# A change to a kernel

A Trainium2 kernel in raw Bass. Each change is traced through the code before it is run; then its result is given, and at the end why.

## The inputs

The reference program's inputs, by name, type and shape:

~~~text
L0_attn_x: float32 [16, 256, 128]
L0_attn_wq: float32 [16, 64, 128]
L0_attn_wk: float32 [16, 64, 128]
L0_attn_wv: float32 [16, 64, 128]
L0_attn_wo: float32 [128, 1024]
L0_ffn_w1: float32 [8, 128, 64]
L0_ffn_b1: float32 [8, 64]
L0_ffn_w2: float32 [8, 64, 128]
L0_ffn_b2: float32 [8, 128]
L0_ffn_centroids: float32 [8, 128]
L0_ffn_w_route: float32 [8, 128]
L1_attn_in_proj_w: float32 [644, 128]
L1_attn_out_proj_w: float32 [128, 256]
L1_attn_A_log: float32 [4]
L1_attn_dt_bias: float32 [4]
L1_attn_Dparam: float32 [4]
L1_attn_ln_w: float32 [256]
L1_attn_ln_b: float32 [256]
L1_attn_ni_w: float32 [128]
L1_attn_ni_b: float32 [128]
L1_attn_no_w: float32 [128]
L1_attn_no_b: float32 [128]
L1_ffn_Wqkv: float32 [6, 128, 3072]
L1_ffn_q_scale: float32 [6, 64]
L1_ffn_k_scale: float32 [6, 64]
L1_ffn_Wo: float32 [6, 1024, 128]
L1_ffn_ln_g: float32 [6, 128]
L1_ffn_ln_b: float32 [6, 128]
L1_ffn_W1: float32 [6, 128, 682]
L1_ffn_b1: float32 [6, 682]
L1_ffn_W2: float32 [6, 341, 128]
L1_ffn_b2: float32 [6, 128]
~~~

## The kernel

This version passes the check below. Parts that the changes do not touch are left out, as marked.

~~~python
from contextlib import ExitStack
import numpy as np
import concourse.bass as bass
from concourse import mybir
F32 = mybir.dt.float32
BF16 = mybir.dt.bfloat16
I32 = mybir.dt.int32
ALU = mybir.AluOpType
ACT = mybir.ActivationFunctionType
AX = mybir.AxisListType
P = 128
D = 128
NB = 16
S = 256
T = S // P
H = 16
# ... lines 17 to 19 left out
NE = 8
# ... lines 21 to 24 left out
FI = int(D * 4 * 2 / 3)
# ... lines 26 to 36 left out
def program(nc, a, out):
    ctx = ExitStack()
    with ctx:
# ... lines 40 to 43 left out
        bank = {n: ctx.enter_context(nc.psum_tensor(n, [P, 512], F32))
# ... lines 45 to 48 left out
        ov = [bank["ov0"], bank["ov1"]]
        x = sb("x", [P, NB * T, D])
        y = sb("y", [P, NB * T, D])
# ... lines 52 to 60 left out
        w_o = sb("w_o", [P, 8, D])
        w_moe1 = sb("w_moe1", [P, EH])
        w_moe2 = sb("w_moe2", [P, 4, D])
        b_moe1 = sb("b_moe1", [1, EH])
        b_moe2 = sb("b_moe2", [NE, D])
        route = sb("route", [P, 2 * NE])
        cent = sb("cent", [NE, D])
        w_in = sb("w_in", [P, 2 * DI + 2 * NS + SH])
        w_out = sb("w_out", [P, 2, D])
        ni = sb("ni", [P, 2])
        lnw = sb("lnw", [P, 2, 2])
        now = sb("now", [P, 2, D])
# ... lines 73 to 77 left out
        w_f2 = sb("w_f2", [P, 3, D])
        b_f1 = sb("b_f1", [P, DEPTH, 6])
        b_f2 = sb("b_f2", [P, DEPTH, D])
        tabs = sb("tabs", [P, 4, T, DH])
        cur = sb("cur", [P, T, D])
        mid = sb("mid", [P, T, D])
        xn = sb("xn", [P, T, D])
        xn2 = sb("xn2", [P, T, D])
        xt = sb("xt", [P, S])
        xt2 = sb("xt2", [P, S])
# ... lines 88 to 100 left out
        ot = sb("ot", [P, 8, S])
        hid = sb("hid", [P, 3, S])
        raw = sb("raw", [P, 2, 512])
        xm = sb("xm", [P, T, D])
# ... lines 105 to 110 left out
        gate_t = sb("gate_t", [NE, S])
# ... lines 112 to 121 left out
        ot2 = ot[:, :, :].rearrange("p t n -> p (t n)")
# ... lines 123 to 167 left out
        core = "scores max_done exp_done pt_tr pt_done pv_done o_done o_tr ot_done wo_done state_done "
        A = signals("a_", core + "mean_done xnorm_done xn_done tr_x xt_done xt_now qkt_done qk_done qk_moved tr_v v_done "
                    "route_ps sumsq_in sumsq gate_in gate_exp lg_done gate_tr gatet_done moe_h moe_gelu moe_gated moe_tr "
                    "moet_done link_p link_a alink_p")
        C = signals("c_", "mean0 rstd0 mean1 rstd1 mean2 rstd2 mean3 rstd3 xn_done tr_x xt_done zx bcd bct zx_out bcd_out "
                    "bct_out sq_out dt_in dt_exp soft lb_done cums lrow arg_done dec1 dec_done g_ps gm_done guard_ps "
                    "gmx_done flag_tr flag_out scan_ok y_ps y_out yn_done yn_tr yt_done o_ps x_done link_f link_b alink_f alink_b")
        B = signals("b_", core + "cur_in tr_x xt_done proj sq_done ssq_done ssum_done raw_done r_done rot_cos rot_sin rot_sum rot_done "
# ... lines 176 to 179 left out
        def W2_LOADS():
# ... lines 181 to 189 left out
            yield now[:, 0, :], a["no_w"].rearrange("(a n) -> a n", a=1).broadcast_to((P, D))
            yield now[:, 1, :], a["no_b"].rearrange("(a n) -> a n", a=1).broadcast_to((P, D))
# ... lines 192 to 201 left out
            yield b_f2[:, :, :], a["b_f2"].rearrange("(a l) n -> a l n", a=1).broadcast_to((P, DEPTH, D))
# ... lines 203 to 205 left out
        def exact_scan(pool, par):
            with nc.allow_non_contiguous_dma("rare path"):
# ... lines 208 to 221 left out
                with pool.Fori(0, S // STEPS) as n:
                    at = n * STEPS
                    for i in range(STEPS):
                        moved(pool.dma_start(e_bc[:, i:i + 1, :],
                                             d_bcd[bass.ds(at + i, 1), 0:2 * NS].unsqueeze(0).broadcast_to((P, 1, 2 * NS))))
                    for hh in range(2):
                        for e in range(2):
                            h = 2 * hh + e
                            moved(pool.dma_start(e_dec[64 * e:64 * e + 64, :, hh],
                                                 d_dec[bass.ds(at, STEPS), h].unsqueeze(0).broadcast_to((64, STEPS))))
                        moved(pool.dma_start(e_x[:, hh, :], d_x[bass.ds(at, STEPS), P * hh:P * hh + P].rearrange("s p -> p s")))
                    for i in range(STEPS):
                        for hh in range(2):
# ... lines 235 to 237 left out
                            did(pool.tensor_tensor(hs, hs, e_t[:, :], ALU.add))
# ... lines 239 to 241 left out
                            while w >= 1:
                                dst = e_t[:, 0:w] if w > 1 else e_y[:, hh, i:i + 1]
                                did(pool.tensor_tensor(dst, e_t[:, 0:w], e_t[:, w:2 * w], ALU.add))
                                w //= 2
                    for hh in range(2):
                        moved(pool.dma_start(d_y[bass.ds(at, STEPS), P * hh:P * hh + P].rearrange("s p -> p s"), e_y[:, hh, :]))
                for t in range(T):
                    moved(pool.dma_start(c_y[:, t, :], d_y[P * t:P * t + P, :]))
        def wait(eng, s, n):
            if not isinstance(n, int) or n > 0:
                eng.wait_ge(s, n)
# ... lines 253 to 264 left out
        def pe_scores(pe, G, u, h, span, mask, q_t, k_t):
            cols = tile_cols(span)
            b = DH * (h % 2)
            wait(pe, G["exp_done"], after(u * H, h - 1))
# ... lines 269 to 274 left out
        def pe_turn(pe, G, u, h, span):
            pe.wait_ge(G["exp_done"], u * H + h + 1)
            wait(pe, G["pt_done"], after(u * H, h - 1))
# ... lines 278 to 285 left out
        def pe_weigh(pe, G, u, h, vals):
            pe.wait_ge(G["pt_done"], u * H + h + 1)
            if h % HALF == 0:
                wait(pe, G["o_done"], u * 2 + h // HALF)
# ... lines 290 to 292 left out
            pe.matmul(ov[0][:, c:c + DH], q[:, 0:128], vv[0], start=True, stop=True)
            pe.matmul(ov[1][:, c:c + DH], q[:, 128:256], vv[1], start=True, stop=False)
            pe.matmul(ov[1][:, c:c + DH], q[:, 256:384], vv[0], start=False, stop=True).then_inc(G["pv_done"], 1)
# ... lines 296 to 301 left out
        def act_exp(act, G, u, h, span):
            cols = tile_cols(span)
            act.wait_ge(G["max_done"], u * H + h + 1)
            wait(act, G["pt_tr"], after(u * H, h - 1))
# ... lines 306 to 324 left out
        def pe_turn_out(pe, G, u):
            for g in range(4):
                t, hf = g // 2, g % 2
                if g == 0:
                    pe.wait_ge(G["o_done"], u * 2 + 2)
                    pe.wait_ge(G["pt_done"], u * H + H)
                if g >= 2:
                    pe.wait_ge(G["ot_done"], u * 4 + g - 1)
                for j in range(4):
                    m = pe.transpose(tp[g % 2][:, 128 * j:128 * j + 128],
                                     o[:, t, 512 * hf + 128 * j:512 * hf + 128 * j + 128], ident[:, :])
                m.then_inc(G["o_tr"], 1)
        def on_dve(h):
            return h % 4 != 3
        def pt_copy(eng, G, u, h, span, copy):
            n = 256 + (WINDOW if span is LOCAL else P)
            eng.wait_ge(G["pt_tr"], u * H + h + 1)
            wait(eng, G["pv_done"], after(u * H, h - 1))
            wait(eng, G["pt_done"], u * H + h)
# ... lines 344 to 355 left out
        def dve_norm(dve, G, u, hf, link):
            dve.wait_ge(G["pv_done"], u * H + HALF * (hf + 1))
            link(dve.reciprocal(rinv[:, :, HALF * hf:HALF * hf + HALF], rs[:, :, HALF * hf:HALF * hf + HALF]))
            for t in range(T):
                m = dve.tensor_tensor(
                    o[:, t, 512 * hf:512 * hf + 512].rearrange("p (h e) -> p h e", h=HALF),
                    ov[t][:, :].rearrange("p (h e) -> p h e", h=HALF),
                    rinv[:, t, HALF * hf:HALF * hf + HALF].unsqueeze(2).broadcast_to((P, HALF, DH)), ALU.mult)
            m.then_inc(G["o_done"], 1)
        def out_copy(eng, G, u, g, copy):
            eng.wait_ge(G["o_tr"], u * 4 + g + 1)
            wait(eng, G["ot_done"], u * 4 + g)
            t, hf = g // 2, g % 2
            copy(ot[:, 4 * hf:4 * hf + 4, P * t:P * t + P],
                 tp[g % 2][:, :].rearrange("p (c n) -> p c n", c=4)).then_inc(G["ot_done"], 1)
        def act_heads(act, G, u, span, extra):
            act_exp(act, G, u, 0, span)
            act_exp(act, G, u, 1, span)
            for h in range(H):
                if not on_dve(h):
                    pt_copy(act, G, u, h, span, lambda o_, i_: act.activation(o_, i_, ACT.Copy))
                if h + 2 < H:
                    act_exp(act, G, u, h + 2, span)
                extra(h)
        def stats(dve, link, src, s, m_v):
            dve.bn_stats(s, src).then_inc(link.sem, 1)
            link.n[0] += 1
            dve.wait_ge(link.sem, link.it * link.per + link.n[0])
            dve.tensor_copy(carrier[:, 0:1], eps_c[:, 0:1])
            return dve.bn_aggr(m_v, s)
        def rstd(act, link, m_v, r):
            link(act.activation(r[:, 1:2], m_v[:, 1:2], ACT.Ln, bias=eps_c[:, 0:1]))
# ... lines 388 to 401 stand in the diff
                        pe.wait_ge(A["qk_done"], u * 8 + 8)
                    if g >= 2:
                        pe.wait_ge(A["v_done"], u * 4 + g - 1)
# ... lines 405 to 410 stand in the diff
                for t in range(T):
# ... lines 412 to 419 stand in the diff
                    wait(pe, A["moe_gelu"], i * T)
                    for t in range(T):
                        m = pe.transpose(pj[1][:, P * t:P * t + P], xn[:, t, :], ident[:, :])
                    m.then_inc(A["tr_x"], 1)
                if new and h in A_PAIR:
                    p = h - A_PAIR[0]
                    if p == 0:
                        pe.wait_ge(A["xt_done"], i + 1)
                    wait(pe, A["qk_done"], i * 8 + p)
                    for n in range(2):
                        m = pe.matmul(pj[1][:, S * n:S * n + S], w_big[:, INNER * n + P * p:INNER * n + P * p + P],
                                      xt2[:, :], start=True, stop=True)
                    m.then_inc(A["qkt_done"], 1)
                if old and h in (4, 5):
                    t = h - 4
                    pe.wait_ge(A["moe_gated"], u * T + t + 1)
                    wait(pe, A["moet_done"], u * T + t)
                    for c in range(4):
                        m = pe.transpose(pj[0][:, P * c:P * c + P], rb[:, t, P * c:P * c + P], ident[:, :])
                    m.then_inc(A["moe_tr"], 1)
                if old and h == 6:
                    pe.wait_ge(A["moet_done"], u * T + T)
                    for t in range(T):
                        m = pe.transpose(pj[0][0:NE, P * t:P * t + P], lg[:, t, 56:64], ident[:, :])
                    m.then_inc(A["gate_tr"], 1)
            if not old:
                for h in range(H):
# ... lines 447 to 473 stand in the diff
                for g in (1, 3):
                    dve.wait_ge(A["tr_v"], u * 4 + g + 1)
                    wait(dve, A["v_done"], u * 4 + g)
                    dve.tensor_copy(v[:, g // 2, 512:1024], pj[1][:, :]).then_inc(A["v_done"], 1)
                dve.wait_ge(A["route_ps"], u + 1)
                dve.wait_ge(A["sumsq"], u * T + T)
                for t in range(T):
                    q = lg[:, t, :]
                    link(dve.tensor_scalar(q[:, 32:40], ov[1][:, 16 * t:16 * t + 8], sm[:, t, 4:5], None, ALU.mult))
                    link(dve.tensor_tensor(q[:, 0:8], q[:, 32:40], ov[1][:, 16 * t + 8:16 * t + 16], ALU.add))
                    dve.tensor_copy(carrier[:, 0:1], eps_c[:, 0:1])
# ... lines 485 to 490 stand in the diff
                        stats(dve, link_p, x_new[t], st[:, t, :], mv[:, t, :]).then_inc(A["mean_done"], 1)
                if new and h == 2:
                    for t in range(T):
                        dve.wait_ge(A["xnorm_done"], i * T + t + 1)
                        dve.tensor_scalar(xn[:, t, :], x_new[t], mv[:, t, 0:1], sm[:, t, 0:1], ALU.subtract, ALU.mult
                                          ).then_inc(A["xn_done"], 1)
                if new and h == 3:
                    dve.wait_ge(A["tr_x"], i + 1)
                    dve.tensor_copy(xt2[:, :], pj[1][:, 0:S]).then_inc(A["xt_done"], 1)
                if new and h == 4:
                    dve.wait_ge(A["xn_done"], i * T + T)
                    for t in range(T):
                        m = dve.tensor_tensor_reduce(hid[:, t, 0:D], xn[:, t, :], xn[:, t, :], 1.0, 0.0, ALU.mult, ALU.add,
                                                     sm[:, t, 5:6])
                    link_p(m)
                    dve.tensor_scalar(sm[:, :, 2:3], sm[:, :, 5:6], 1e-24, None, ALU.max).then_inc(A["sumsq_in"], 1)
                if new and h in A_PAIR and (h - A_PAIR[0]) % 2 == 1:
                    p = h - A_PAIR[0]
                    dve.wait_ge(A["qkt_done"], i * 8 + p + 1)
                    dve.wait_ge(A["qk_done"], i * 8 + p)
                    if p == 1:
                        wait(dve, A["qk_moved"], i * 2)
                    dve.tensor_scalar(rq[:, p, 0:S], pj[1][:, 0:S], 0.125, None, ALU.mult)
                    dve.tensor_copy(rq[:, p, S:2 * S], pj[1][:, S:2 * S]).then_inc(A["qk_done"], 1)
                if old and h == 1:
                    for t in range(T):
                        q = lg[:, t, :]
                        dve.wait_ge(A["gate_exp"], u * T + t + 1)
                        link(dve.tensor_tensor(q[:, 24:32], q[:, 24:32], q[:, 16:24], ALU.mult))
                        link(dve.tensor_reduce(q[:, 41:42], q[:, 24:32], AX.X, ALU.add))
                        link(dve.reciprocal(q[:, 42:43], q[:, 41:42]))
                        link(dve.tensor_scalar(q[:, 56:64], q[:, 24:32], q[:, 42:43], None, ALU.mult))
                    dve.tensor_copy(carrier[:, 0:1], eps_c[:, 0:1]).then_inc(A["lg_done"], 1)
                if old and h in (4, 5):
                    t = h - 4
                    dve.wait_ge(A["moe_tr"], u * T + t + 1)
                    dve.tensor_copy(moe_t[:, :, P * t:P * t + P], pj[0][:, :].rearrange("p (c n) -> p c n", c=4)
                                    ).then_inc(A["moet_done"], 1)
                if old and h == 6:
                    dve.wait_ge(A["gate_tr"], u + 1)
                    dve.tensor_copy(gate_t[:, :], pj[0][0:NE, 0:S]).then_inc(A["gatet_done"], 1)
            if not old:
                for h in range(H):
                    extra(h)
# ... lines 535 to 561 stand in the diff
            act.preload_act_table_set("natural_log_exp_and_others")
            def extra(h):
                if old and h == 0:
                    for t in range(T):
                        q = lg[:, t, :]
                        act.wait_ge(A["gate_in"], u * T + t + 1)
                        act.activation(q[:, 16:24], q[:, 0:8], ACT.Exp, bias=q[:, 40:41]).then_inc(A["gate_exp"], 1)
                if new and h == 1:
                    for t in range(T):
                        act.wait_ge(A["mean_done"], i * T + t + 1)
                        rstd(act, link_p, mv[:, t, :], sm[:, t, 0:2]).then_inc(A["xnorm_done"], 1)
                if new and h == 5:
                    for t in range(T):
                        act.wait_ge(A["sumsq_in"], i + 1)
                        link_p(act.activation(sm[:, t, 3:4], sm[:, t, 2:3], ACT.Ln, scale=2.0 ** 20))
                        act.activation(sm[:, t, 4:5], sm[:, t, 3:4], ACT.Exp, scale=-0.5, bias=eps_c[:, 1:2]
                                       ).then_inc(A["sumsq"], 1)
                if new and h in A_PAIR and (h - A_PAIR[0]) % 2 == 0:
                    p = h - A_PAIR[0]
                    act.wait_ge(A["qkt_done"], i * 8 + p + 1)
                    wait(act, A["qk_done"], i * 8 + p)
                    if p == 0:
                        wait(act, A["qk_moved"], i * 2)
                    act.activation(rq[:, p, 0:S], pj[1][:, 0:S], ACT.Copy, scale=0.125)
                    act.activation(rq[:, p, S:2 * S], pj[1][:, S:2 * S], ACT.Copy).then_inc(A["qk_done"], 1)
            if not old:
                for h in range(H):
# ... lines 589 to 596 stand in the diff
        def c_pe(pe, i, par):
            front, back = c_stages(i)
            k = i - 1
            if back:
                gm, xs = c_gm[1 - par], c_x[1 - par]
                pe.wait_ge(C["gm_done"], k + 1)
                wait(pe, C["x_done"], k)
                for h in range(SH):
                    c = slice(64 * h, 64 * h + 64)
                    c1 = slice(DI + 64 * h, DI + 64 * h + 64)
                    pe.matmul(tp[1][:, c], gm[:, h, 0:P], xs[:, 0, c], start=True, stop=True)
                    pe.matmul(tp[1][:, c1], gm[:, h, P:2 * P], xs[:, 0, c], start=True, stop=False)
                    m = pe.matmul(tp[1][:, c1], gm[:, h, 2 * P:3 * P], xs[:, 1, c], start=False, stop=True)
                m.then_inc(C["y_ps"], 1)
            if front:
                pe.wait_ge(C["xn_done"], i * T + T)
                wait(pe, C["arg_done"], i * 8)
                for t in range(T):
                    m = pe.transpose(tp[0][:, P * t:P * t + P], xn[:, t, :], ident[:, :])
                m.then_inc(C["tr_x"], 1)
            if back:
                dec, sqs = c_dec[1 - par], c_sq[1 - par]
                wait(pe, C["flag_out"], k)
                wait(pe, C["yt_done"], k * T)
                pe.wait_ge(C["dec_done"], k * 3 + 3)
                pe.wait_ge(C["sq_out"], k * T + T)
                pe.wait_ge(C["zx_out"], k * T + T)
                for h in range(SH):
                    pe.matmul(ov[0][:, P * h:P * h + P], dec[:, h, 0:P], sqs[:, 0, h, :], start=True, stop=True)
                    pe.matmul(ov[1][:, P * h:P * h + P], dec[:, h, P:2 * P], sqs[:, 0, h, :], start=True, stop=False)
                    m = pe.matmul(ov[1][:, P * h:P * h + P], dec[:, h, 2 * P:3 * P], sqs[:, 1, h, :], start=False, stop=True)
                m.then_inc(C["guard_ps"], 1)
            if front:
                pe.wait_ge(C["xt_done"], i + 1)
                wait(pe, C["dec_done"], i * 3)
                wait(pe, C["gm_done"], i)
                for t in range(T):
                    pe.matmul(pj[t][:, :], xt[:, P * t:P * t + P], w_in[:, 0:512], start=True, stop=True).then_inc(C["zx"], 1)
                    pe.matmul(bcd_bank[t], xt[:, P * t:P * t + P], w_in[:, 512:644], start=True, stop=True
                              ).then_inc(C["bcd"], 1)
                for n in range(2):
                    m = pe.matmul(sc[0][0:NS, S * n:S * n + S], w_in[:, 512 + NS * n:512 + NS * n + NS], xt[:, :],
                                  start=True, stop=True)
                m.then_inc(C["bct"], 1)
            if back:
                pe.wait_ge(C["gmx_done"], k + 1)
                pe.transpose(ov[0][0:1, 0:P], flag[:, 0:1], ident[:, :]).then_inc(C["flag_tr"], 1)
# ... lines 644 to 659 left out
            if back:
                for t in range(T):
                    pe.wait_ge(C["yn_done"], k * T + t + 1)
                    for c in range(2):
                        m = pe.transpose(ov[1][:, DI * t + P * c:DI * t + P * c + P], c_yn[:, t, P * c:P * c + P], ident[:, :])
# ... lines 665 to 667 left out
                for t in range(T):
                    for c in range(2):
                        m = pe.matmul(tp[1][:, D * t:D * t + D], c_yt[:, c, P * t:P * t + P], w_out[:, c, :],
# ... lines 671 to 673 left out
        def c_dve(dve, i, par):
# ... lines 675 to 679 left out
            if front:
                x_t = [x[:, bass.ds(i * T + t, 1), :].rearrange("p a n -> p (a n)") for t in range(T)]
                y_t = [y[:, bass.ds(i * T + t, 1), :].rearrange("p a n -> p (a n)") for t in range(T)]
# ... lines 683 to 695 left out
            if back:
# ... lines 697 to 700 left out
                for t in range(T):
                    link_b(dve.tensor_reduce(gmx[:, t, 0:8], ov[t][:, :].rearrange("p (h n) -> p h n", n=64), AX.X, ALU.max))
# ... lines 703 to 710 left out
            if front:
# ... lines 712 to 715 left out
                dve.tensor_tensor(dts[:, 0, :].rearrange("p (t h) -> p t h", t=T), c_bcd[par][:, :, 128:132],
                                  hp[:, 1, :].unsqueeze(1).broadcast_to((P, T, SH)), ALU.add).then_inc(C["dt_in"], 1)
            if back:
                dve.wait_ge(C["flag_tr"], k + 1)
                wait(dve, C["scan_ok"], k)
                dve.tensor_reduce(flag1[0:1, 0:1], ov[0][0:1, 0:P], AX.X, ALU.max).then_inc(C["flag_out"], 1)
            if back:
                dve.wait_ge(C["scan_ok"], k + 1)
                link_b(dve.tensor_copy(flag[:, 1:2], eps_c[:, 0:1]))
                link_b(dve.tensor_tensor(c_yn[:, :, :], c_yn[:, :, :], c_y[:, :, :], ALU.add))
# ... lines 726 to 729 left out
            if front:
                dve.wait_ge(C["dt_exp"], i + 1)
                link(dve.tensor_scalar(d[1], d[1], 1.0, None, ALU.min))
                link(dve.tensor_scalar(d[2], d[1], 2.0, None, ALU.add))
# ... lines 734 to 736 left out
                link(dve.tensor_scalar(d[4], d[3], 2.0 / 7, 2.0 / 5, ALU.mult, ALU.add))
                link(dve.tensor_tensor(d[4], d[4], d[3], ALU.mult))
                link(dve.tensor_scalar(d[4], d[4], 2.0 / 3, None, ALU.add))
                link(dve.tensor_tensor(d[4], d[4], d[3], ALU.mult))
                link(dve.tensor_scalar(d[4], d[4], 2.0, None, ALU.add))
# ... lines 742 to 753 left out
            if front:
# ... lines 755 to 758 left out
                for g in range(8):
                    dve.wait_ge(C["lrow"], i * 2 + g // 4 + 1)
                    dve.scalar_tensor_tensor(c_arg[:, g, :], pj[g // 4][:, P * (g % 4):P * (g % 4) + P], dts[:, 6, g:g + 1],
                                             later[:, :], ALU.subtract, ALU.add).then_inc(C["arg_done"], 1)
                dve.wait_ge(C["g_ps"], i + 1)
                link(dve.tensor_copy(c_g, sc[1][:, 0:384]))
            if back:
                dve.wait_ge(C["o_ps"], k + 1)
                link_b(dve.tensor_scalar(xn2[:, :, :].rearrange("p t n -> p (t n)"), tp[1][:, 0:2 * D], 10.0, -10.0,
# ... lines 768 to 775 left out
            if back:
# ... lines 777 to 779 left out
                link_b(dve.tensor_tensor(xn2[:, :, :], xn2[:, :, :], now[:, 0, :].unsqueeze(1).broadcast_to((P, T, D)), ALU.mult))
                link_b(dve.tensor_tensor(xn2[:, :, :], xn2[:, :, :], now[:, 1, :].unsqueeze(1).broadcast_to((P, T, D)), ALU.add))
                xs = x[:, bass.ds(k * T, T), :]
                dve.tensor_tensor(xs, xs, xn2[:, :, :], ALU.add).then_inc(C["x_done"], 1)
# ... lines 784 to 787 left out
        def c_act(act, i, par):
# ... lines 789 to 792 left out
            if front:
# ... lines 794 to 798 left out
                act.activation(xt[:, :], tp[0][:, 0:S], ACT.Identity, scale=ni[:, 0:1], bias=ni[:, 1:2]).then_inc(C["xt_done"], 1)
                act.preload_act_table_set("silu_and_others")
                for t in range(T):
                    act.wait_ge(C["zx"], i * T + t + 1)
                    act.activation(c_x[par][:, t, :], pj[t][:, 256:512], ACT.Copy)
# ... lines 804 to 809 left out
                act.activation(c_bt, sc[0][0:NS, 0:S], ACT.Copy)
                act.activation(c_ct, sc[0][0:NS, S:2 * S], ACT.Copy).then_inc(C["bct_out"], 1)
# ... lines 812 to 822 left out
            if back:
                for t in range(T):
                    act.wait_ge(C["yn_tr"], k * T + T)
                    for c in range(2):
                        m = act.activation(c_yt[:, c, P * t:P * t + P], ov[1][:, DI * t + P * c:DI * t + P * c + P],
# ... lines 828 to 840 left out
        def c_pool(pool, k, par):
# ... lines 842 to 844 left out
            pool.tensor_tensor(carrier[:, 1:2], eps_c[:, 0:1], eps_c[:, 0:1], ALU.add)
# ... lines 846 to 854 left out
        def b_stages(i):
            known = isinstance(i, int)
            return [not known or 0 <= i - n < NU for n in (-1, 0, 1, 2, 3)]
        def layer_of(n):
            return n // NB
        def read_out(pe, *uses):
            for there, s, n in uses:
                if there:
                    return wait(pe, s, n)
        def b_pe(pe, i, par):
            nxt, new, att, ffn, last = b_stages(i)
            u, w, z = i - 1, i - 2, i - 3
            qk_out, v_out, raw_out = B["qkt_done"], B["v_done"], B["raw_done"]
            ot_out, hid_out = B["ot_done"], B["hid_out"]
# ... lines 869 to 873 left out
            def turn_out(n, g, bank):
                hf, t = g // 2, g % 2
                pe.wait_ge(B["o_done"], n * 2 + hf + 1)
# ... lines 877 to 879 left out
            def hidden(n, c, bank):
                f0, fn = FC[c]
                for a_ in range(2):
                    m = pe.matmul(bank[0:fn, S * a_:S * a_ + S], w_f1[:, FI * a_ + f0:FI * a_ + f0 + fn], xt2[:, :],
                                  start=True, stop=True)
                m.then_inc(B["hid_ps"], 1)
            def bank0(h):
                if h == 0 and last:
                    read_out(pe, (att, qk_out, u * 8 + 6), (True, hid_out, z * 3 + 2))
                    hidden(z, 2, pj[0])
                if h == 1 and att:
                    read_out(pe, (last, hid_out, z * 3 + 3), (True, qk_out, u * 8 + 6))
                    turn_qk(u, 6)
                if h == 2 and ffn:
                    read_out(pe, (att, qk_out, u * 8 + 7), (last, hid_out, z * 3 + 3))
# ... lines 895 to 898 left out
                if h == 4:
                    read_out(pe, (att, qk_out, u * 8 + 8), (ffn, ot_out, w * 4 + 3), (last, hid_out, z * 3 + 3))
                    if last:
                        pe.wait_ge(B["hid_done"], z * 3 + 3)
                        for t in range(T):
                            acc = pj[0][:, S + D * t:S + D * t + D]
                            for c, (f0, fn) in enumerate(FC):
                                m = pe.matmul(acc, hid[0:fn, c, P * t:P * t + P], w_f2[0:fn, c, :], start=(c == 0),
                                              stop=(c == 2))
                        m.then_inc(B["f_done"], 1)
                    if ffn:
                        pe.wait_ge(ot_out, w * 4 + 4)
                        pe.wait_ge(o_in, 16 * (layer_of(w) + 1))
                        for t in range(T):
                            for c in range(8):
                                m = pe.matmul(pj[0][:, D * t:D * t + D], ot[:, c, P * t:P * t + P], w_o[:, c, :],
                                              start=(c == 0), stop=(c == 7))
                        m.then_inc(B["wo_done"], 1)
                if h in TURN_SLOT and new:
                    g = TURN_SLOT[h]
                    if g == 0:
                        read_out(pe, (att and not ffn, qk_out, u * 8 + 8), (ffn, B["mid_done"], w + 1))
                        if last:
                            pe.wait_ge(B["state_done"], z + 1)
                    else:
                        between = {1: (ffn, B["midt_done"], w + 1), 2: (ffn, B["back_out"], w + 1),
                                   3: (att, ot_out, u * 4 + 1), 4: (ffn, B["xt2_done"], w + 1),
                                   5: (nxt, B["xt_done"], i + 2)}[g]
                        read_out(pe, between, (True, qk_out, i * 8 + g))
                    turn_qk(i, g)
                if h == 6 and ffn:
                    read_out(pe, (new, qk_out, i * 8 + 1), (last, B["state_done"], z + 1))
# ... lines 931 to 955 left out
            def bank1(h):
                if h in QK_SLOT and new:
                    g = QK_SLOT[h]
                    if g == 0:
                        pe.wait_ge(B["xt_done"], i + 1)
# ... lines 961 to 963 left out
                    before = {0: ((last, hid_out, z * 3 + 2), (att, raw_out, u * 8 + 8)),
# ... lines 965 to 985 left out
                if h == 3 and ffn:
                    read_out(pe, (new, raw_out, i * 8 + 2), (last, hid_out, z * 3 + 2))
# ... lines 988 to 1027 left out
        def turned(eng, n, par, g, copy):
            t, k, hf = GROUPS[g]
            eng.wait_ge(B["qkt_ready"], n * 8 + g + 1)
            wait(eng, B["qkt_done"], n * 8 + g)
            copy((kts if k else qts)[par][:, 4 * hf:4 * hf + 4, P * t:P * t + P],
                 pj[0][:, :].rearrange("p (c n) -> p c n", c=4)).then_inc(B["qkt_done"], 1)
        def raw_copy(eng, n, g, copy):
            eng.wait_ge(B["proj"], n * 8 + g + 1)
            wait(eng, B["rot_cos"], after(n * 8, g - 1))
            wait(eng, B["rot_sin"], after(n * 8, g - 1))
            copy(raw[:, g % 2, :], pj[1][:, :]).then_inc(B["raw_done"], 1)
        def turned_out(eng, n, g, bank, copy):
            hf, t = g // 2, g % 2
            eng.wait_ge(B["o_tr"], n * 4 + g + 1)
            wait(eng, B["ot_done"], n * 4 + g)
            copy(ot[:, 4 * hf:4 * hf + 4, P * t:P * t + P], bank[:, :].rearrange("p (c n) -> p c n", c=4)
                 ).then_inc(B["ot_done"], 1)
        def b_dve(dve, i, par):
            nxt, new, att, ffn, last = b_stages(i)
# ... lines 1047 to 1050 left out
            def squares(n, g):
# ... lines 1052 to 1054 left out
                dve.tensor_reduce(ss[:, g, :], sq[:, g % 2, :].rearrange("p (h e) -> p h e", h=HALF), AX.X, ALU.add
# ... lines 1056 to 1069 left out
            def copy_out(h):
# ... lines 1071 to 1078 left out
                if h == 5 and ffn:
                    dve.wait_ge(B["wo_done"], w + 1)
                    if last:
                        dve.wait_ge(B["mid_kept"], z + 1)
                    dve.tensor_tensor(mid[:, :, :], y[:, bass.ds((w % NB) * T, T), :],
                                      pj[0][:, 0:2 * D].rearrange("p (t n) -> p t n", t=T), ALU.add
                                      ).then_inc(B["mid_done"], 1)
                if h == 5 and last:
# ... lines 1087 to 1089 left out
                    ys = y[:, bass.ds((z % NB) * T, T), :]
                    dve.tensor_tensor(ys, ys, pj[0][:, S:S + 2 * D].rearrange("p (t n) -> p t n", t=T), ALU.add
                                      ).then_inc(B["state_done"], 1)
# ... lines 1093 to 1102 left out
                if h == 13 and ffn:
                    dve.wait_ge(B["xn2_tr"], w + 1)
                    gb = ln_gb[:, bass.ds(layer_of(w), 1), :].rearrange("p a n -> p (a n)")
                    dve.tensor_scalar(xt2[:, :], pj[0][:, 0:S], gb[:, 0:1], gb[:, 1:2],
                                      ALU.mult, ALU.add).then_inc(B["xt2_done"], 1)
                if h == 15 and nxt:
                    dve.wait_ge(B["tr_x"], i + 2)
                    shifted(dve, xshs[1 - par], pj[0], B["xt_done"])
            def extra(h):
# ... lines 1112 to 1121 left out
                if last and h == 2:
                    fb = b_f1[:, bass.ds(layer_of(z), 1), :].rearrange("p a n -> p (a n)")
                    for c, (f0, fn) in enumerate(FC):
                        dve.wait_ge(B["hid_gelu"], z * 3 + c + 1)
                        dve.scalar_tensor_tensor(hid[0:fn, c, :], hsb[0:fn, c, 0:S], fb[0:fn, c:c + 1],
                                                 gel[0:fn, c, :], ALU.add, ALU.mult).then_inc(B["hid_done"], 1)
# ... lines 1128 to 1145 left out
        def b_act(act, i, par):
            nxt, new, att, ffn, last = b_stages(i)
# ... lines 1148 to 1151 left out
            copy = lambda o_, i_: act.activation(o_, i_, ACT.Copy)
# ... lines 1153 to 1160 left out
            def copy_out(h):
                if new and h % 2 == 1 and h != 3:
                    raw_copy(act, i, h // 2, copy)
                if h == 0 and last:
                    hidden_out(z, 1, pj[1])
                if h == 1 and last:
# ... lines 1167 to 1178 left out
                if h == 14 and ffn:
                    if last:
                        act.wait_ge(B["hid_done"], z * 3 + 3)
                    hidden_out(w, 0, pj[1])
            def extra(h):
# ... lines 1184 to 1187 left out
                if new and h % 2 == 1:
                    g = h // 2
                    act.wait_ge(B["raw_done"], i * 8 + g + 1)
                    wait(act, B["ssum_done"], after(i * 8, g - 1))
# ... lines 1192 to 1196 left out
                if h == 1 and last:
                    act.preload_act_table_set("gelu_and_others")
                    fb = b_f1[:, bass.ds(layer_of(z), 1), :].rearrange("p a n -> p (a n)")
# ... lines 1200 to 1217 left out
        def b_cur(pool, n, first_layer=False):
            if not first_layer:
                pool.wait_ge(B["state_done"], n - NB + 1)
            wait(pool, B["tr_x"], n)
            pool.tensor_copy(cur[:, :, :], y[:, bass.ds((n % NB) * T, T), :]).then_inc(B["cur_in"], 1)
        def b_keep(pool, n):
            pool.wait_ge(B["mid_done"], n + 1)
            pool.tensor_tensor(y[:, bass.ds((n % NB) * T, T), :], mid[:, :, :],
                               b_f2[:, bass.ds(layer_of(n), 1), :].broadcast_to((P, T, D)), ALU.add).then_inc(B["mid_kept"], 1)
        def b_rotate(pool, i, groups):
            for g in groups:
# ... lines 1229 to 1240 left out
                pool.tensor_tensor(rq[:, g, :], rq[:, g, :], rb[:, g % 2, :], ALU.add).then_inc(B["rot_sum"], 1)
# ... lines 1242 to 1253 left out
        def _(sp):
# ... lines 1255 to 1258 left out
            for dst, src in ((o[:, 0, 0:672], a["masks"]),
                             (w_o[:, :, :], a["w_o0"].rearrange("(c p) n -> p c n", p=P)),
                             (w_moe1[:, :], a["w_moe1"]), (w_moe2[:, :, :], a["w_moe2"].rearrange("(c p) n -> p c n", p=P)),
                             (b_moe1[:, :], a["b_moe1"]), (b_moe2[:, :], a["b_moe2"])):
# ... lines 1263 to 1267 left out
            def layer_weights(l):
                wq = a["w_qkv"][bass.ds(l, 1), :, :]
# ... lines 1270 to 1275 left out
                wait(sp, B["v_ps"], l * NB * 4)
                sp.dma_start(w_big[:, 2 * INNER:3 * INNER], wq[:, :, 2 * INNER:3 * INNER].rearrange("a p n -> p (a n)")
                             ).then_inc(v_in, 16)
                wait(sp, B["wo_done"], l * NB)
                sp.dma_start(w_o[:, :, :], a["w_o"][bass.ds(l, 1), :, :].rearrange("a (c p) n -> p (a c) n", p=P)
                             ).then_inc(o_in, 16)
                wait(sp, B["f_done"], l * NB)
                sp.dma_start(w_f1[:, :], a["w_f1"][bass.ds(l, 1), :, :].rearrange("a p n -> p (a n)")).then_inc(f_in, 16)
                for c, (f0, fn) in enumerate(FC):
                    sp.dma_start(w_f2[0:fn, c, :], a["w_f2"][bass.ds(l, 1), f0:f0 + fn, :].rearrange("a p n -> p (a n)")
                                 ).then_inc(f_in, 16)
            sp.wait_ge(A["wo_done"], NB * T)
# ... lines 1288 to 1297 left out
        def _(pool):
# ... lines 1299 to 1315 left out
            pool.wait_ge(A["state_done"], NB)
            pool.memset(prob[:, :, 256:352], 0.0).then_inc(prob_clear, 1)
            pool.memset(pt[:, :, 256 + WINDOW:384], 0.0).then_inc(prob_clear, 1)
            def rotary_tables(l):
                for k in range(4):
                    for lo, n, at in (((0, DH, 0),) if k % 2 == 0 else ((0, 32, 32), (32, 32, 0))):
                        pool.tensor_tensor(tabs[:, k, :, lo:lo + n], rot[:, k, :, lo:lo + n],
                                           qk_scale[:, bass.ds(l, 1), k // 2, at:at + n].broadcast_to((P, T, n)), ALU.mult
                                           ).then_inc(tabs_done, 1)
            pool.wait_ge(w2_in, 16 * N_W2)
            rotary_tables(0)
            b_cur(pool, 0, first_layer=True)
            b_pool(pool, 0, first_layer=True, keep=False)
            b_pool(pool, 1, first_layer=True, keep=False)
            with pool.Fori(2, NB - 1) as i:
                b_pool(pool, i, first_layer=True)
            b_pool(pool, NB - 1)
            with pool.Fori(1, DEPTH) as l:
                rotary_tables(l)
                with pool.Fori(0, NB) as b:
                    b_pool(pool, l * NB + b)
            b_keep(pool, NU - 2)
            b_keep(pool, NU - 1)
            for b in range(NB):
                pool.wait_ge(B["state_done"], (DEPTH - 1) * NB + b + 1)
                pool.tensor_tensor(x[:, b * T:b * T + T, :], x[:, b * T:b * T + T, :], y[:, b * T:b * T + T, :],
                                   ALU.add).then_inc(x_final, 1)
        @block.tensor
        def _(pe):
            pe.wait_ge(prep_ok, 2)
            pe.wait_ge(first_in, 16 * N_FIRST)
            pe.transpose(tp[0][:, 0:NE], cent[:, :], ident[0:NE, 0:NE]).then_inc(prep_t, 1)
            pe.wait_ge(prep_ok, 3)
            pe.wait_ge(prep, 6)
            pe.wait_ge(consts_in, 16 * N_CONST)
            a_pe(pe, 0)
            a_pe(pe, 1)
# ... lines 1353 to 1358 stand in the diff
            c_pe(pe, 1, 1)
            with pe.Fori(0, (NB - 2) // 2) as j:
                c_pe(pe, j * 2 + 2, 0)
                c_pe(pe, j * 2 + 3, 1)
            c_pe(pe, NB, 0)
            pe.wait_ge(C["x_done"], NB)
            pe.wait_ge(prob_clear, 2)
            for i in range(-1, 4):
                b_pe(pe, i, i % 2)
            with pe.Fori(0, (NU - 4) // 2) as j:
                b_pe(pe, j * 2 + 4, 0)
                b_pe(pe, j * 2 + 5, 1)
            for i in range(NU, NU + 3):
                b_pe(pe, i, i % 2)
        @block.vector
        def _(dve):
            dve.wait_ge(first_in, 16 * N_FIRST)
            dve.wait_ge(consts_in, 16 * N_CONST)
            dve.tensor_copy(ident_bf[:, :], ident[:, :])
            dve.tensor_copy(causal_bf[:, :], o[:, 0, 0:384])
            dve.tensor_copy(local_bf[:, :], o[:, 0, 384:672]).then_inc(prep_ok, 1)
            dve.wait_ge(prep_t, 1)
            dve.tensor_copy(route[:, 0:NE], tp[0][:, 0:NE]).then_inc(prep_ok, 1)
            dve.wait_ge(first_in, 16 * N_FIRST)
            dve.wait_ge(xrest_in, 16)
            a_dve(dve, 0)
            a_dve(dve, 1)
# ... lines 1386 to 1391 stand in the diff
            with dve.Fori(0, (NB - 2) // 2) as j:
                c_dve(dve, j * 2 + 2, 0)
                c_dve(dve, j * 2 + 3, 1)
            c_dve(dve, NB, 0)
            for i in range(-1, 4):
                b_dve(dve, i, i % 2)
            with dve.Fori(0, (NU - 4) // 2) as j:
                b_dve(dve, j * 2 + 4, 0)
                b_dve(dve, j * 2 + 5, 1)
            for i in range(NU, NU + 3):
                b_dve(dve, i, i % 2)
        @block.scalar
        def _(act):
            act.wait_ge(first_in, 16 * N_FIRST)
            act.wait_ge(prep, 6)
            act.activation(lg[0:NE, 0, 0:1], cent[:, 0:1], ACT.Copy).then_inc(prep_a, 1)
            act.wait_ge(prep_a, 1)
            act.activation(rb[0:NE, 0, 0:D], cent[:, :], ACT.Square, accum_out=eps_c[0:NE, 2:3]).then_inc(prep_a, 1)
            act.wait_ge(prep_a, 2)
            act.activation(eps_c[0:NE, 3:4], eps_c[0:NE, 2:3], ACT.Ln, scale=2.0 ** 20).then_inc(prep_a, 1)
            act.wait_ge(prep_a, 3)
            act.activation(eps_c[0:NE, 2:3], eps_c[0:NE, 3:4], ACT.Exp, scale=-0.5, bias=eps_c[0:NE, 1:2]).then_inc(prep_a, 1)
            act.wait_ge(prep_a, 4)
            act.activation(cent[:, :], cent[:, :], ACT.Copy, scale=eps_c[0:NE, 2:3]).then_inc(prep_ok, 1)
            a_act(act, 0)
            a_act(act, 1)
# ... lines 1418 to 1423 stand in the diff
            act.activation(neg_a[:, :], neg_a[:, :], ACT.Copy, scale=-1.0).then_inc(prep_ok, 1)
            act.preload_act_table_set("natural_log_exp_and_others")
            c_act(act, 0, 0)
            c_act(act, 1, 1)
            with act.Fori(0, (NB - 2) // 2) as j:
                c_act(act, j * 2 + 2, 0)
                c_act(act, j * 2 + 3, 1)
            c_act(act, NB, 0)
            act.preload_act_table_set("natural_log_exp_and_others")
            for i in range(-1, 4):
                b_act(act, i, i % 2)
            with act.Fori(0, (NU - 4) // 2) as j:
                b_act(act, j * 2 + 4, 0)
                b_act(act, j * 2 + 5, 1)
            for i in range(NU, NU + 3):
                b_act(act, i, i % 2)
def host_constants():
    i = np.arange(S)
    causal = np.where(i[None, :] <= i[:, None], 0.0, MASKED)
    near = np.where((i[None, :] <= i[:, None]) & (i[None, :] >= i[:, None] - WINDOW), 0.0, MASKED)
    def pack(m, span):
        return np.concatenate([m[P * t:P * t + P, k0:k0 + kn] for t, (k0, kn) in enumerate(span)], 1)
    half = np.arange(0, DH, 2, dtype=np.float32)
    freqs = i[:, None].astype(np.float32) * (1.0 / 10000.0 ** (half / DH)).astype(np.float32)[None, :]
    freqs = np.concatenate([freqs, freqs], -1)
    power = (i.astype(np.float32) - S // 2) / (WINDOW // 2)
# ... lines 1450 to 1462 left out
def layouts(i):
    t = np.ascontiguousarray
    g = {k: np.asarray(v) for k, v in i.items()}
    return {
        "x": g["L0_attn_x"],
        "w_qkv0": t(np.concatenate([g[k].reshape(INNER, D).T for k in ("L0_attn_wq", "L0_attn_wk", "L0_attn_wv")], 1)),
# ... lines 1469 to 1471 left out
        "w_moe1": t(g["L0_ffn_w1"].transpose(1, 0, 2).reshape(D, EH)),
        "w_moe2": g["L0_ffn_w2"].reshape(EH, D),
        "b_moe1": g["L0_ffn_b1"].reshape(1, EH),
        "b_moe2": g["L0_ffn_b2"],
# ... lines 1476 to 1481 left out
        "w_qkv": g["L1_ffn_Wqkv"], "w_o": g["L1_ffn_Wo"],
# ... lines 1483 to 1487 left out
def kernel(**inputs):
# ... lines 1489 to 1494 left out
    out = nc.dram_tensor("out_x", (NB, S, D), F32, kind="ExternalOutput").ap()
# ... lines 1496 to 1498 left out
~~~

## The check

Each version is built for the chip and then run in the instruction-level simulator with its race detector on. The run must end, and the outputs must be finite and agree with the reference within bounds. A version can fail by a data race, a semaphore race, a deadlock, NaN or inf, wrong values, a read of memory that it has not written, or a refusal by the build. The simulator fills memory that was never written with NaN and refuses most reads of bytes that still belong to an earlier tile.

## Change 1, to the kernel above

~~~diff
--- before.py
+++ after.py
@@ -388,14 +388,13 @@
             return act.activation(r[:, 0:1], r[:, 1:2], ACT.Exp, scale=-0.5)
         def a_stages(i):
             known = isinstance(i, int)
-            return (not known or i < NB), (not known or i > 0)
+            return (not known or i < NB), (not known or 0 < i <= NB), (not known or i > 1)
         A_PAIR = [5, 6, 7, 8, 9, 10, 11, 12]
         def a_pe(pe, i):
-            new, old = a_stages(i)
-            u = i - 1
+            new, old, last = a_stages(i)
+            u, w = i - 1, i - 2
             if old:
                 pe.wait_ge(A["xt_now"], u + 1)
-                wait(pe, A["state_done"], u)
                 for g in range(4):
                     t, c = g // 2, g % 2
                     if g == 1:
@@ -405,6 +404,10 @@
                     pe.matmul(pj[g % 2][:, :], xt[:, P * t:P * t + P],
                               w_big[:, 2 * INNER + 512 * c:2 * INNER + 512 * c + 512], start=True, stop=True
                               ).then_inc(A["tr_v"], 1)
+            if last:
+                pe_turn_out(pe, A, w)
+            if old:
+                wait(pe, A["o_done"], u * 2)
                 for t in range(T):
                     m = pe.matmul(ov[1][:, 16 * t:16 * t + 16], xt[:, P * t:P * t + P], route[:, :], start=True, stop=True)
                 m.then_inc(A["route_ps"], 1)
@@ -412,8 +415,21 @@
                     pe.wait_ge(A["v_done"], u * 4 + 3 + t)
                     pe.matmul(pj[t][:, :], xt[:, P * t:P * t + P], w_moe1[:, :], start=True, stop=False)
                     pe.matmul(pj[t][:, :], ones[0:1, :], b_moe1[:, :], start=False, stop=True).then_inc(A["moe_h"], 1)
+            if last:
+                pe.wait_ge(A["ot_done"], w * 4 + 4)
+                pe.wait_ge(A["gatet_done"], w + 1)
+                for t in range(T):
+                    acc = ov[0][:, D * t:D * t + D]
+                    for c in range(8):
+                        pe.matmul(acc, ot[:, c, P * t:P * t + P], w_o[:, c, :], start=(c == 0), stop=False)
+                    for c in range(4):
+                        pe.matmul(acc, moe_t[:, c, P * t:P * t + P], w_moe2[:, c, :], start=False, stop=False)
+                    pe.matmul(acc, gate_t[:, P * t:P * t + P], b_moe2[:, :], start=False, stop=True).then_inc(A["wo_done"], 1)
+            if old:
                 pe.wait_ge(A["gate_in"], u * T + T)
                 pe.wait_ge(A["qk_moved"], u * 2 + 2)
+                if last:
+                    pe.wait_ge(A["state_done"], w + 1)
             def extra(h):
                 if new and h == 3:
                     pe.wait_ge(A["xn_done"], i * T + T)
@@ -447,27 +463,16 @@
                     extra(h)
                 return
             pe_heads(pe, A, u, CAUSAL, causal_bf, extra)
-            pe_turn_out(pe, A, u)
-            pe.wait_ge(A["ot_done"], u * 4 + 4)
-            pe.wait_ge(A["gatet_done"], u + 1)
-            for t in range(T):
-                acc = ov[0][:, D * t:D * t + D]
-                for c in range(8):
-                    pe.matmul(acc, ot[:, c, P * t:P * t + P], w_o[:, c, :], start=(c == 0), stop=False)
-                for c in range(4):
-                    pe.matmul(acc, moe_t[:, c, P * t:P * t + P], w_moe2[:, c, :], start=False, stop=False)
-                pe.matmul(acc, gate_t[:, P * t:P * t + P], b_moe2[:, :], start=False, stop=True).then_inc(A["wo_done"], 1)
         moe_t = sq[:, :, :].rearrange("p a n -> p (a n)").rearrange("p (c n) -> p c n", c=4)
         def a_dve(dve, i):
-            new, old = a_stages(i)
-            u = i - 1
+            new, old, last = a_stages(i)
+            u, w = i - 1, i - 2
             if new:
                 link_p = chain(dve, A["link_p"], i, 3)
                 x_new = [x[:, bass.ds(i * T + t, 1), :].rearrange("p a n -> p (a n)") for t in range(T)]
             if old:
                 link = chain(dve, A["link_a"], u, 18)
                 dve.wait_ge(A["xt_done"], u + 1)
-                wait(dve, A["wo_done"], u * T)
                 dve.tensor_copy(xt[:, :], xt2[:, :]).then_inc(A["xt_now"], 1)
                 dve.wait_ge(A["qk_done"], u * 8 + 8)
                 dve.tensor_copy(qt[:, :, :], rq[:, :, 0:S]).then_inc(A["qk_moved"], 1)
@@ -485,6 +490,13 @@
                     link(dve.max(q[:, 8:16], q[:, 0:8]))
                     link(dve.tensor_scalar(q[:, 40:41], q[:, 8:9], -1.0, None, ALU.mult))
                     dve.tensor_scalar(q[:, 24:32], q[:, 0:8], q[:, 9:10], None, ALU.is_ge).then_inc(A["gate_in"], 1)
+            if last:
+                for g in (1, 3):
+                    out_copy(dve, A, w, g, dve.tensor_copy)
+                dve.wait_ge(A["wo_done"], w * T + T)
+                xs = x[:, bass.ds(w * T, T), :]
+                dve.tensor_tensor(xs, xs, ov[0][:, 0:T * D].rearrange("p (t n) -> p t n", t=T), ALU.add
+                                  ).then_inc(A["state_done"], 1)
             def extra(h):
                 if new and h == 0:
                     for t in range(T):
@@ -535,27 +547,24 @@
                 return
             dve_heads(dve, A, u, CAUSAL, link, extra)
             dve_norm(dve, A, u, 1, link)
-            for g in (1, 3):
-                out_copy(dve, A, u, g, dve.tensor_copy)
-            dve.wait_ge(A["wo_done"], u * T + T)
-            xs = x[:, bass.ds(u * T, T), :]
-            dve.tensor_tensor(xs, xs, ov[0][:, 0:T * D].rearrange("p (t n) -> p t n", t=T), ALU.add
-                              ).then_inc(A["state_done"], 1)
             assert link.n[0] == link.per, link.n
         def a_act(act, i):
-            new, old = a_stages(i)
-            u = i - 1
+            new, old, last = a_stages(i)
+            u, w = i - 1, i - 2
             if new:
                 link_p = chain(act, A["alink_p"], i, 4)
             if old:
                 act.preload_act_table_set("gelu_and_others")
                 act.wait_ge(A["qk_done"], u * 8 + 8)
-                wait(act, A["wo_done"], u * T)
                 act.activation(kt[:, :, :], rq[:, :, S:2 * S], ACT.Copy).then_inc(A["qk_moved"], 1)
                 for g in (0, 2):
                     act.wait_ge(A["tr_v"], u * 4 + g + 1)
                     wait(act, A["v_done"], u * 4 + g)
                     act.activation(v[:, g // 2, 0:512], pj[0][:, :], ACT.Copy).then_inc(A["v_done"], 1)
+            if last:
+                for g in (0, 2):
+                    out_copy(act, A, w, g, lambda o_, i_: act.activation(o_, i_, ACT.Copy))
+            if old:
                 for t in range(T):
                     act.wait_ge(A["moe_h"], u * T + t + 1)
                     act.activation(rb[:, t, :], pj[t][:, :], ACT.Gelu).then_inc(A["moe_gelu"], 1)
@@ -589,8 +598,6 @@
                     extra(h)
                 return
             act_heads(act, A, u, CAUSAL, extra)
-            for g in (0, 2):
-                out_copy(act, A, u, g, lambda o_, i_: act.activation(o_, i_, ACT.Copy))
         def c_stages(i):
             known = isinstance(i, int)
             return not known or i < NB, not known or i > 0
@@ -1353,6 +1360,7 @@
             with pe.Fori(2, NB) as i:
                 a_pe(pe, i)
             a_pe(pe, NB)
+            a_pe(pe, NB + 1)
             pe.wait_ge(w2_in, 16 * N_W2)
             pe.wait_ge(A["state_done"], NB)
             c_pe(pe, 0, 0)
@@ -1386,6 +1394,7 @@
             with dve.Fori(2, NB) as i:
                 a_dve(dve, i)
             a_dve(dve, NB)
+            a_dve(dve, NB + 1)
             dve.wait_ge(w2_in, 16 * N_W2)
             c_dve(dve, 0, 0)
             c_dve(dve, 1, 1)
@@ -1418,6 +1427,7 @@
             with act.Fori(2, NB) as i:
                 a_act(act, i)
             a_act(act, NB)
+            a_act(act, NB + 1)
             act.wait_ge(w2_in, 16 * N_W2)
             act.activation(neg_a[:, :], hp[:, 0, :], ACT.Exp).then_inc(prep_a, 1)
             act.wait_ge(prep_a, 5)
~~~

### Trace

1. Hunks in order.
 - `a_stages` returns three flags. `last` marks unit w = i-2, and `old` now ends at i = NB.
 - `a_pe` front: drops `wait(pe, A["state_done"], u)`.
 - `a_pe`: `pe_turn_out(pe, A, w)` (banks `tp`, buffer `o`, semaphores `o_tr`/`ot_done`) now sits between the v matmuls and the route matmuls. A wait on `o_done` u*2 guards `ov[1]`.
 - `a_pe`: the `w_o`/`w_moe2` accumulation into `ov[0]` for w follows the `moe_h` matmuls. A `state_done` w+1 wait precedes the heads.
 - `a_pe` tail: the old output block goes, with its `ot_done` and `gatet_done` waits.
 - `a_dve`: drops the `wo_done` wait before the `xt` write. After the gate loop it adds `out_copy` for g 1 and 3 of w and the `x` update; the old tail goes.
 - `a_act`: drops the `wo_done` wait before the `kt` write. `out_copy` for g 0 and 2 of w moves between the v copies and the Gelu; the old tail goes.
 - An extra pass `NB + 1` is added on all three engines.

2. Stages by hand.
 - Pass 0: new only.
 - Pass 1: new and old (u=0), no last.
 - Passes 2..15 run in `Fori(2, NB)` with i unknown, so all three flags are true. Pass 2 has u=1, w=0; pass 15 has u=14, w=13.
 - Pass 16: old (u=15) and last (w=14). Pass 17: last only (w=15).
 - In pass 17 `link` and `link_p` are not made, and with neither `new` nor `old` no branch uses them; `if not old` returns. Every unit 0..15 gets one output block, so `state_done` would reach NB. This closes.

3. Does the `xt` write lose its guard? `dve.tensor_copy(xt[:, :], xt2[:, :])` must follow PE's reads of `xt` for the earlier unit. In that unit's pass DVE waited `moe_tr` u*T+t+1 at h 4 and 5, and PE issues those transposes after the `moe_h` matmuls. The Trainium skill's TensorE page states that matmuls complete in program order, so the reads are over.

4. Does `kt` lose its guard? ACT previously ran `act_exp` for h=15, which waits `max_done` w*16+16. The lines that tie `max_done` to the scores are left out, though its wait order points to all sixteen scores being complete. `qt` is guarded on DVE by `pv_done` w*16+16 in `dve_norm`. For `v`, both copiers wait `tr_v` u*4+g+1, which PE raises after the last `pe_weigh` of w.

5. Bank `pj[0]`: the old tail's `gatet_done` wait came before the next pass's g=0 v matmul. Now that matmul is preceded by `pe.wait_ge(A["xt_now"], u + 1)`. DVE issues the `xt` copy after the `gate_t` copy at h=6, and the `pv_done` waits of the later heads stand between them. ScalarE and VectorE queues are strict FIFO by the skill's PSUM page, so the `pj[0]` read precedes the `xt_now` increment.

6. Banks `ov`: the route matmuls write `ov[1]` after `wait(pe, A["o_done"], u * 2)`. With u=1 that is 2, both norms of unit 0. The output accumulation in `ov[0]` follows on PE under the same wait, and `pe_weigh` for u cannot touch `ov[0]` before `state_done` w+1. No overlap is found there.

7. Are the three engines' new orders compatible? Take pass 2: u=1, w=0.
 - Entry values: `ot_done` = 0 and `o_tr` = 0, because pass 1 no longer turns anything out. `route_ps` = 1 from pass 1, `o_done` = 2, `pt_done` = 16.
 - PE: waits `xt_now` 2, issues the v matmuls g 0..3 with `v_done` waits up to 6, then enters `pe_turn_out(pe, A, w)`.

8. Inside `pe_turn_out`, w=0.
 - g=0: waits `o_done` 2 and `pt_done` 16, both met; writes `tp[0]`; `o_tr` becomes 1.
 - g=1: writes `tp[1]`; `o_tr` becomes 2.
 - g=2: `pe.wait_ge(G["ot_done"], u * 4 + g - 1)` asks 1.
 - g=3: asks 2.
 - Only after g=3 does PE reach `m.then_inc(A["route_ps"], 1)`.

9. ACT in pass 2: copies `kt`, does v copies g 0 and 2, then `out_copy` g=0 with `o_tr` 1 and no `ot_done` wait (0). `ot_done` becomes 1. Then `out_copy` g=2 waits `o_tr` 3 and `ot_done` 2. PE's g=2 proceeds on `ot_done` 1 and raises `o_tr` to 3; ACT still needs `ot_done` 2.

10. DVE in pass 2: `xt` copy, `qt` copy, v copies g 1 and 3, then the unchanged line `dve.wait_ge(A["route_ps"], u + 1)`, which asks 2. The new `for g in (1, 3): out_copy(dve, A, w, g, ...)` stands below that wait and below the whole gate loop. Can anything else raise `ot_done` from 1 to 2? Only `out_copy` raises it, and g=1 belongs to DVE alone.

11. The cycle follows. PE at g=3 holds for `ot_done` 2, which needs DVE's g=1 copy. DVE holds for `route_ps` 2, which needs PE's route matmuls behind g=3. ACT holds for `ot_done` 2 as well. `route_ps` rises once per pass, so pass 1's increment cannot serve. No timing avoids it, since each wait is in its engine's program order.

12. Remaining places. `moe_t` and `gate_t` are read by PE for w before the u transposes that lead to their rewriting, so PE order guards them. `o` is rewritten only after `pv_done` of u, past the turn-out. Operands keep their former engines and memories, so nothing new is offered for refusal.

13. Weighing: the only fault found is the PE/DVE cycle, certain on the first pass through `Fori(2, NB)`, before any output of the deferred block exists. The dropped waits lead to no earlier race in what is printed. The forecast is that the run stops with PE waiting on `ot_done` and DVE on `route_ps`.

Verdict before the run: it deadlocks (chance of passing: 2 in 100).

### Result

The version deadlocked.

~~~text
DeadlockException: Deadlock detected!
simulate(): machine quiescent with 14 timeline(s) still parked — deadlock:
  Core 0: PE waits for ACT, ACT waits for DVE, DVE waits for PE.
  The program has branches, so an instruction said to be still to come may never run.
  Core 0: PE is stuck at I-3808 (Matmult, kernel.py:334): a_ot_done (Sem124) is 1 and must be >= 2. ACT I-10826 (Activation, kernel.py:566) adds 1 on each pass of its loop, and ACT is stuck in that loop at I-10833; 11 more instructions would add to it.
  Core 0: ACT is stuck at I-10833 (Activation, kernel.py:566): a_ot_done (Sem124) is 1 and must be >= 2. DVE I-7631 (TensorCopy, kernel.py:369) would add 1, but comes 23 instructions after I-13166, where DVE is stuck; 11 more instructions would add to it.
  Core 0: DVE is stuck at I-13166 (FusedRegOps, just before kernel.py:487): a_route_ps (Sem138) is 1 and must be >= 2. PE I-3816 (Matmult, kernel.py:412) would add 1, but comes 6 instructions af
~~~

## Trying a fix

Steps 10 and 11 found this fault. PE at I-3808 and ACT at I-10833 need `ot_done` (Sem124) at 2; DVE at I-13166 needs `route_ps` (Sem138) at 2, queued behind PE's turn-out. The message is cut there. DVE's turned copies must precede its `route_ps` wait.

~~~diff
--- before.py
+++ after.py
@@ -481,4 +481,8 @@
                     wait(dve, A["v_done"], u * 4 + g)
                     dve.tensor_copy(v[:, g // 2, 512:1024], pj[1][:, :]).then_inc(A["v_done"], 1)
+            if last:
+                for g in (1, 3):
+                    out_copy(dve, A, w, g, dve.tensor_copy)
+            if old:
                 dve.wait_ge(A["route_ps"], u + 1)
                 dve.wait_ge(A["sumsq"], u * T + T)
@@ -492,6 +496,4 @@
                     dve.tensor_scalar(q[:, 24:32], q[:, 0:8], q[:, 9:10], None, ALU.is_ge).then_inc(A["gate_in"], 1)
             if last:
-                for g in (1, 3):
-                    out_copy(dve, A, w, g, dve.tensor_copy)
                 dve.wait_ge(A["wo_done"], w * T + T)
                 xs = x[:, bass.ds(w * T, T), :]
~~~

DVE now copies g=1 and g=3 after its v copies, as ACT does with g=0 and g=2, so PE finishes g=3 and reaches the route matmuls. The x update stays after the gates, and PE raises `wo_done` before it waits `gate_in` and `state_done`, so no second cycle shows. Signal counts stay unchanged, and pass 17 still copies under `last`. The remaining risk is a race through a left-out line that the dropped waits used to guard. Chance of passing: 85 in 100.

The patched version passed the check.

The pass confirms that the PE, ACT and DVE waits no longer form a cycle; the patched version was not run on a chip. The patch cures the fault. "DVE's turned copies must precede its `route_ps` wait" holds for g=1 only: PE's g=3 asks `ot_done` 2, and its wait for 4 comes after the `route_ps` increment. Moving g=3 as well puts DVE's gate work for u behind that copy.

## Why change 1 failed

The rule is the code's own: each engine runs its stream in order, so an increment that stands behind a wait cannot help to meet that wait.

In the original kernel the turn-out and all four `out_copy` calls stood after the heads, with no `route_ps` wait between them.

A chip would hang too: the Trainium skill's page on debugging hangs lists unsatisfiable semaphore waits as a cause. Not run on a chip.

The trace in hindsight. The cause was found before the run: steps 8 to 11 decided it, and they hold. Step 4 leans on left-out lines for `kt`, and says so. The patched version still leaves out the `state_done` wait at the front of `a_pe` and the `wo_done` waits before the `xt` and `kt` copies, and it keeps the deferral to w and pass `NB + 1`, so in the simulator those show no fault. It also leaves the `xt` copy where the change had it, so the run agrees with the arguments of steps 3 and 5.

To carry over. When a block shared by several engines is moved earlier in each stream, follow each wait in the block to the increment that meets it, and check that no wait in front of that increment needs something the waiting engine does only later; here PE's g=3 turn needs DVE's g=1 copy and stands before PE raises `route_ps`, while DVE put that copy after waiting for `route_ps`.
